# Attention phase: separate load semaphores and two-unit-ahead prefetch of the bias strips

A Trainium2 kernel in raw Bass, reviewed for correctness before it was run.

## The reference

~~~python
import numpy as np
import jax
import jax.numpy as jnp
def _softmax(x, axis=-1):
    return jax.nn.softmax(x, axis=axis)
def _gelu(x):
    return jax.nn.gelu(x, approximate=True)
def _silu(x):
    return jax.nn.silu(x)
def _sigmoid(x):
    return jax.nn.sigmoid(x)
def _layernorm(x, axis=-1, eps=1e-05):
    m = jnp.mean(x, axis=axis, keepdims=True)
    v = jnp.var(x, axis=axis, keepdims=True)
    return (x - m) / jnp.sqrt(v + eps)
def _scatter_add(tgt, idx, src, axis=0):
    return tgt.at[idx].add(src)
def _segment_sum(src, seg, n):
    return jax.ops.segment_sum(src, seg, n)
kernel_name = 'mk_macaron_d1_jaxref_r8_90b18b'
def setup_inputs(seed: int=0):
    np.random.seed(seed)
    _w = jnp.asarray
    def _L0_attn_setup():
        import math
        import jax, jax.numpy as jnp
        import numpy as np
        NUM_BUCKETS = 32
        MAX_DISTANCE = 128
        def relative_position_bucket(relative_position, num_buckets=NUM_BUCKETS, max_distance=MAX_DISTANCE):
            num_buckets = num_buckets // 2
            rel_buckets = (relative_position > 0).astype(jnp.int32) * num_buckets
            rp = jnp.abs(relative_position)
            max_exact = num_buckets // 2
            is_small = rp < max_exact
            rp_large = max_exact + (jnp.log(rp.astype(jnp.float32) / max_exact) / math.log(max_distance / max_exact) * (num_buckets - max_exact)).astype(jnp.int32)
            rp_large = jnp.minimum(rp_large, num_buckets - 1)
            return rel_buckets + jnp.where(is_small, rp, rp_large)
        def compute_bias(q_len, k_len, rel_bias_table):
            ctx = jnp.arange(q_len)[:, None]
            mem = jnp.arange(k_len)[None, :]
            buckets = relative_position_bucket(mem - ctx)
            bias = rel_bias_table[buckets]
            return jnp.transpose(bias, (2, 0, 1))[None]
        key = jax.random.key(seed)
        k1, k2, k3, k4 = jax.random.split(key, 4)
        B, N, E, H = (4, 256, 128, 16)
        x = jax.random.normal(k1, (B, N, E), dtype=jnp.float32)
        w_qkv = jax.random.normal(k2, (3 * E, E), dtype=jnp.float32) * E ** (-0.5)
        w_proj = jax.random.normal(k3, (E, E), dtype=jnp.float32) * E ** (-0.5)
        b_proj = jnp.zeros((E,), dtype=jnp.float32)
        rel_bias_table = jax.random.normal(k4, (NUM_BUCKETS, H), dtype=jnp.float32)
        return {'x': x, 'w_qkv': w_qkv, 'w_proj': w_proj, 'b_proj': b_proj, 'rel_bias_table': rel_bias_table}
    _L0_attn_in = _L0_attn_setup()
    def _L0_ffn_setup():
        import jax, jax.numpy as jnp
        import numpy as np
        B, N, D, H, E = (4, 128, 128, 16, 8)
        DK = D // H
        HID = 4 * D
        EPS = 1e-05
        def _layernorm(x, w, b):
            m = jnp.mean(x, axis=-1, keepdims=True)
            v = jnp.mean(jnp.square(x - m), axis=-1, keepdims=True)
            return (x - m) * jax.lax.rsqrt(v + EPS) * w + b
        def _msa(x, w_qkv, w_proj):
            b, n, d = x.shape
            qkv = (x @ w_qkv).reshape(b, n, 3, H, DK)
            q = qkv[:, :, 0].transpose(0, 2, 1, 3)
            k = qkv[:, :, 1].transpose(0, 2, 1, 3)
            v = qkv[:, :, 2].transpose(0, 2, 1, 3)
            attn = jnp.einsum('bhnd,bhmd->bhnm', q, k) * (1.0 / np.sqrt(DK))
            attn = jax.nn.softmax(attn, axis=-1)
            y = jnp.einsum('bhnm,bhmd->bhnd', attn, v)
            y = y.transpose(0, 2, 1, 3).reshape(b, n, d)
            return y @ w_proj
        def _moe_mlp(x, gate_w, gate_b, w1, w2):
            b, n, d = x.shape
            xf = x.reshape(b * n, d)
            logits = xf @ gate_w + gate_b
            one_hot = jax.nn.one_hot(jnp.argmax(logits, axis=-1), E, dtype=xf.dtype)
            h = jax.nn.gelu(jnp.einsum('td,edh->teh', xf, w1), approximate=True)
            y = jnp.einsum('teh,ehd->ted', h, w2)
            out = jnp.einsum('te,ted->td', one_hot, y)
            return out.reshape(b, n, d)
        key = jax.random.key(seed)
        ks = jax.random.split(key, 8)
        s = 0.02
        return {'x': jax.random.normal(ks[0], (B, N, D), jnp.float32), 'ln1_w': jnp.ones((D,), jnp.float32), 'ln1_b': jnp.zeros((D,), jnp.float32), 'w_qkv': jax.random.normal(ks[1], (D, 3 * D), jnp.float32) * s, 'w_proj': jax.random.normal(ks[2], (D, D), jnp.float32) * s, 'ln2_w': jnp.ones((D,), jnp.float32), 'ln2_b': jnp.zeros((D,), jnp.float32), 'gate_w': jax.random.normal(ks[3], (D, E), jnp.float32) * s, 'gate_b': jnp.zeros((E,), jnp.float32), 'w1': jax.random.normal(ks[4], (E, D, HID), jnp.float32) * s, 'w2': jax.random.normal(ks[5], (E, HID, D), jnp.float32) * s}
    _L0_ffn_in = _L0_ffn_setup()
    _d = {'L0_attn_x': _L0_attn_in['x'], 'L0_attn_w_qkv': _L0_attn_in['w_qkv'], 'L0_attn_w_proj': _L0_attn_in['w_proj'], 'L0_attn_b_proj': _L0_attn_in['b_proj'], 'L0_attn_rel_bias_table': _L0_attn_in['rel_bias_table'], 'L0_ffn_ln1_w': _L0_ffn_in['ln1_w'], 'L0_ffn_ln1_b': _L0_ffn_in['ln1_b'], 'L0_ffn_w_qkv': _L0_ffn_in['w_qkv'], 'L0_ffn_w_proj': _L0_ffn_in['w_proj'], 'L0_ffn_ln2_w': _L0_ffn_in['ln2_w'], 'L0_ffn_ln2_b': _L0_ffn_in['ln2_b'], 'L0_ffn_gate_w': _L0_ffn_in['gate_w'], 'L0_ffn_gate_b': _L0_ffn_in['gate_b'], 'L0_ffn_w1': _L0_ffn_in['w1'], 'L0_ffn_w2': _L0_ffn_in['w2']}
    _x0 = _d['L0_attn_x']
    _d['L0_attn_x'] = jax.random.normal(jax.random.fold_in(jax.random.key(seed), 1), (4, 1024, 128), dtype=_x0.dtype)
    del _x0
    return _d
def reference(L0_attn_x, L0_attn_w_qkv, L0_attn_w_proj, L0_attn_b_proj, L0_attn_rel_bias_table, L0_ffn_ln1_w, L0_ffn_ln1_b, L0_ffn_w_qkv, L0_ffn_w_proj, L0_ffn_ln2_w, L0_ffn_ln2_b, L0_ffn_gate_w, L0_ffn_gate_b, L0_ffn_w1, L0_ffn_w2):
    def _L0_attn_ref(x, w_qkv, w_proj, b_proj, rel_bias_table):
        import math
        import jax, jax.numpy as jnp
        import numpy as np
        NUM_BUCKETS = 32
        MAX_DISTANCE = 128
        def relative_position_bucket(relative_position, num_buckets=NUM_BUCKETS, max_distance=MAX_DISTANCE):
            num_buckets = num_buckets // 2
            rel_buckets = (relative_position > 0).astype(jnp.int32) * num_buckets
            rp = jnp.abs(relative_position)
            max_exact = num_buckets // 2
            is_small = rp < max_exact
            rp_large = max_exact + (jnp.log(rp.astype(jnp.float32) / max_exact) / math.log(max_distance / max_exact) * (num_buckets - max_exact)).astype(jnp.int32)
            rp_large = jnp.minimum(rp_large, num_buckets - 1)
            return rel_buckets + jnp.where(is_small, rp, rp_large)
        def compute_bias(q_len, k_len, rel_bias_table):
            ctx = jnp.arange(q_len)[:, None]
            mem = jnp.arange(k_len)[None, :]
            buckets = relative_position_bucket(mem - ctx)
            bias = rel_bias_table[buckets]
            return jnp.transpose(bias, (2, 0, 1))[None]
        B, N, C = x.shape
        H = rel_bias_table.shape[1]
        D = C // H
        scale = D ** (-0.5)
        qkv = x @ w_qkv.T
        qkv = qkv.reshape(B, N, 3, H, D)
        q, k, v = (jnp.transpose(qkv, (2, 0, 3, 1, 4))[i] for i in range(3))
        scores = jnp.einsum('bhqd,bhkd->bhqk', q, k) * scale
        scores = scores + compute_bias(N, N, rel_bias_table)
        attn = jax.nn.softmax(scores, axis=-1)
        out = jnp.einsum('bhqk,bhkd->bhqd', attn, v)
        out = jnp.transpose(out, (0, 2, 1, 3)).reshape(B, N, C)
        out = out @ w_proj.T + b_proj
        return out
    def _L0_ffn_ref(x, ln1_w, ln1_b, w_qkv, w_proj, ln2_w, ln2_b, gate_w, gate_b, w1, w2):
        import jax, jax.numpy as jnp
        import numpy as np
        B, N, D, H, E = (4, 128, 128, 16, 8)
        DK = D // H
        HID = 4 * D
        EPS = 1e-05
        def _layernorm(x, w, b):
            m = jnp.mean(x, axis=-1, keepdims=True)
            v = jnp.mean(jnp.square(x - m), axis=-1, keepdims=True)
            return (x - m) * jax.lax.rsqrt(v + EPS) * w + b
        def _msa(x, w_qkv, w_proj):
            b, n, d = x.shape
            qkv = (x @ w_qkv).reshape(b, n, 3, H, DK)
            q = qkv[:, :, 0].transpose(0, 2, 1, 3)
            k = qkv[:, :, 1].transpose(0, 2, 1, 3)
            v = qkv[:, :, 2].transpose(0, 2, 1, 3)
            attn = jnp.einsum('bhnd,bhmd->bhnm', q, k) * (1.0 / np.sqrt(DK))
            attn = jax.nn.softmax(attn, axis=-1)
            y = jnp.einsum('bhnm,bhmd->bhnd', attn, v)
            y = y.transpose(0, 2, 1, 3).reshape(b, n, d)
            return y @ w_proj
        def _moe_mlp(x, gate_w, gate_b, w1, w2):
            b, n, d = x.shape
            xf = x.reshape(b * n, d)
            logits = xf @ gate_w + gate_b
            one_hot = jax.nn.one_hot(jnp.argmax(logits, axis=-1), E, dtype=xf.dtype)
            h = jax.nn.gelu(jnp.einsum('td,edh->teh', xf, w1), approximate=True)
            y = jnp.einsum('teh,ehd->ted', h, w2)
            out = jnp.einsum('te,ted->td', one_hot, y)
            return out.reshape(b, n, d)
        x = x + _msa(_layernorm(x, ln1_w, ln1_b), w_qkv, w_proj)
        x = x + _moe_mlp(_layernorm(x, ln2_w, ln2_b), gate_w, gate_b, w1, w2)
        return x
    x = L0_attn_x
    x = x + 0.5 * _L0_ffn_ref(_layernorm(x, axis=-1), L0_ffn_ln1_w, L0_ffn_ln1_b, L0_ffn_w_qkv, L0_ffn_w_proj, L0_ffn_ln2_w, L0_ffn_ln2_b, L0_ffn_gate_w, L0_ffn_gate_b, L0_ffn_w1, L0_ffn_w2)
    x = x + _L0_attn_ref(_layernorm(x, axis=-1), L0_attn_w_qkv, L0_attn_w_proj, L0_attn_b_proj, L0_attn_rel_bias_table)
    x = x + 0.5 * _L0_ffn_ref(_layernorm(x, axis=-1), L0_ffn_ln1_w, L0_ffn_ln1_b, L0_ffn_w_qkv, L0_ffn_w_proj, L0_ffn_ln2_w, L0_ffn_ln2_b, L0_ffn_gate_w, L0_ffn_gate_b, L0_ffn_w1, L0_ffn_w2)
    return x
_drawn_inputs = setup_inputs
def setup_inputs(seed=0):
    import zlib
    import numpy as np
    out = dict(_drawn_inputs(seed))
    spreads = {'L0_attn_b_proj': (0.0, 0.1),
     'L0_ffn_ln1_w': (1.0, 0.6),
     'L0_ffn_ln1_b': (0.0, 0.8),
     'L0_ffn_ln2_w': (1.0, 0.6),
     'L0_ffn_ln2_b': (0.0, 2.0),
     'L0_ffn_gate_b': (0.0, 0.304)}
    factors = {'L0_ffn_w_qkv': 8.0,
     'L0_ffn_w_proj': 8.0,
     'L0_attn_rel_bias_table': 3.091,
     'L0_ffn_gate_w': 2.694}
    for name, (base, spread) in spreads.items():
        noise = np.random.default_rng([zlib.crc32(name.encode()), seed]).standard_normal(out[name].shape)
        drawn = base * np.exp(spread * noise) if base else spread * noise
        out[name] = jnp.asarray(drawn.astype(out[name].dtype))
    for name, factor in factors.items():
        out[name] = (out[name] * factor).astype(out[name].dtype)
    return out
~~~

## The kernel before

This version passed the check below.

Parts that the change does not touch are left out, as marked.

~~~python
from contextlib import ExitStack
import numpy as np
import concourse.bass as bass
from concourse import mybir
F32 = mybir.dt.float32
BF16 = mybir.dt.bfloat16
I32 = mybir.dt.int32
ALU = mybir.AluOpType
ACT = mybir.ActivationFunctionType
AX = mybir.AxisListType
P = 128
B, N, C, H = 4, 1024, 128, 16
D = C // H
TILES = B * N // P
GROUPS = TILES // 4
QUADS = H // 4
UNITS = B * QUADS
KT = N // P
HALF = 512
PARTS = 6
SPLIT_ROWS = PARTS * D
MAX_ROWS = 3
STEPS = KT - 1
FAR_ROWS = 3 * STEPS
FAR_AT = 96
MAX_AT = FAR_AT + FAR_ROWS
SCALE = float(D) ** -0.5
EPS = 1e-5
E, HID = 8, 4 * C
MT = TILES + E - 1
BUCKETS = 32
RELS = 2 * N
STRIP = N + 7 * P
MARGIN = 96
NEAR = MARGIN + P + MARGIN
VW = 32
SPLIT_Q = (0, 1, 2, 0, 1, 0)
SPLIT_K = (0, 0, 0, 1, 1, 2)
EXP_STEPS = 2 * KT * 4
MAX_TILES = 2 * 4 * KT
MAX_START = 8
HEADS_JOB = 6
MAXED_FROM = 4096
FREE = 1
SEMAPHORES = 64
MAX_JOB = 10
class Core:
    def sem(self, name):
        self.used += 1
        return self.pool[self.used - 1]
# ... lines 51 to 58 left out
def build(nc, x, out, w, consts):
    with ExitStack() as ctx:
        def sb(name, shape, dt=F32):
            return ctx.enter_context(nc.sbuf_tensor(name, shape, dt))
        def dram(name, shape, dt=F32):
            return nc.dram_tensor(name, shape, dt, kind="Internal").ap()
        k = Core()
        k.w, k.consts = w, consts
        k.pool = [ctx.enter_context(nc.semaphore(f"signal{i}")) for i in range(SEMAPHORES)]
        k.used = 0
        k.passed = ctx.enter_context(nc.semaphore("passed"))
        k.indirect = {n: [ctx.enter_context(nc.semaphore(f"{s}{n}")) for s in ("scattered", "gathered")]
# ... lines 71 to 80 left out
        k.psum = [ctx.enter_context(nc.psum_tensor(f"bank{i}", [P, 512], F32)) for i in range(8)]
# ... lines 82 to 93 left out
        for n, mid in enumerate((False, True, False)):
            wt = w["mid"] if mid else w["ffn"]
            with ExitStack() as scope:
                k.sb = lambda name, shape, dt=F32, n=n, scope=scope: scope.enter_context(
                    nc.sbuf_tensor(f"{name}_{n}", shape, dt))
                phase_project(nc, k, n, wt, mid)
            with ExitStack() as scope:
                k.sb = lambda name, shape, dt=F32, n=n, scope=scope: scope.enter_context(
                    nc.sbuf_tensor(f"{name}_{n}", shape, dt))
                phase_attention(nc, k, n, mid)
            with ExitStack() as scope:
                k.sb = lambda name, shape, dt=F32, n=n, scope=scope: scope.enter_context(
                    nc.sbuf_tensor(f"{name}_{n}", shape, dt))
                if mid:
                    phase_output(nc, k, n, wt, None)
                else:
                    route = phase_output(nc, k, n, wt, w["ffn"])
                    phase_route(nc, k, n, route)
                    phase_experts(nc, k, n, route)
        phase_store(nc, k, out)
def phase_init(nc, k, x):
    c = k.consts
    loaded, prep = k.sem("init_loaded"), k.sem("init_prep")
    zeroed, bias_mm, bias_sb = k.sem("init_zero"), k.sem("bias_mm"), k.sem("bias_sb")
    chain, stored, steps_in = k.sem("bias_chain"), k.sem("init_stored"), k.sem("steps_rows_in")
    by_rel, expanded = k.sem("bias_by_rel"), k.sem("bias_expanded")
    with (
        nc.sbuf_tensor("zeros", [P, 2048], F32) as zeros,
        nc.sbuf_tensor("onehot", [BUCKETS, 2, RELS], F32) as onehot,
        nc.sbuf_tensor("table", [BUCKETS, H], F32) as table,
        nc.sbuf_tensor("bias", [H, 2, RELS], F32) as bias,
        nc.sbuf_tensor("bias_rest", [H, RELS], F32) as rest,
        nc.sbuf_tensor("bias_parts", [H, 4, RELS], BF16) as parts,
        nc.sbuf_tensor("far_parts", [H, 3, P], BF16) as far,
        nc.sbuf_tensor("steps", [FAR_ROWS, N], F32) as steps,
        nc.sbuf_tensor("steps_b", [FAR_ROWS, N], BF16) as steps_b,
        nc.Block() as block,
    ):
        @block.sync
        def _(sp):
# ... lines 134 to 152 left out
            sp.wait_ge(by_rel, 4 * 16)
            for q in range(QUADS):
                sp.dma_start(k.strips[q].rearrange("p j c -> j p c"), bass.AP(
                    k.strip_dram.tensor, q * 4 * RELS + P,
                    [[RELS, 4], [-1, P], [1, STRIP]])).then_inc(expanded, 16)
                for s in range(3):
                    sp.dma_start(k.nears[q, :, :, s, :].rearrange("p j c -> j p c"), bass.AP(
                        k.near_dram.tensor, (s * H + q * 4) * RELS + N - MARGIN,
                        [[RELS, 4], [-1, P], [1, NEAR]])).then_inc(expanded, 16)
# ... lines 162 to 171 left out
            sp.wait_ge(stored, (3 + STEPS) * 16)
            sp.wait_ge(expanded, QUADS * 4 * 16)
        @block.tensor
        def _(pe):
# ... lines 176 to 216 left out
    k.clear(nc)
def phase_project(nc, k, n, wt, mid):
    sem = lambda name: k.sem(f"{name}{n}")
    weights_in, stats, rstd_ready = sem("p_weights"), sem("p_stats"), sem("p_rstd")
    link_sem, normed, turned, turned_sb = sem("p_chain"), sem("p_normed"), sem("p_turned"), sem("p_turned_sb")
    projected, copied, high, rest_ready = sem("p_projected"), sem("p_copied"), sem("p_high"), sem("p_rest")
    middle, split, resid = sem("p_middle"), sem("p_split"), sem("p_resid")
    stored = [sem(f"p_stored{p}") for p in range(2)]
    pads, shifted = sem("p_pads"), sem("p_shifted")
    wq = k.sb("w_qkv", [P, 3, C])
    aff = k.sb("ln1_affine", [P, 2])
# ... lines 228 to 236 left out
    vp = [k.sb(f"p_v{p}", [P, 4, H, VW]) for p in range(2)]
    norms = 1 if mid else 2
    dmas = 2 * PARTS + 1
    links = 2 * norms - 1
    with nc.Block() as block:
        @block.sync
        def _(sp):
            sp.dma_start(wq[:, :, :], wt["qkv"]).then_inc(weights_in, 16)
            if mid:
                sp.dma_start(b_proj[:, :], wt["b_proj"].partition_broadcast(P)).then_inc(weights_in, 16)
            else:
                sp.dma_start(aff[:, :], wt["ln1"]).then_inc(weights_in, 16)
            with sp.Fori(0, GROUPS // 2) as i:
                for p in range(2):
                    g = i * 2 + p
                    half = bass.ds(p * 512, 512)
                    sp.wait_ge(split, g + 1)
                    sp.sem_inc(k.passed, 1)
                    for r in range(PARTS):
                        sp.dma_start(k.q_dram[bass.ds(i, 1), r * D:(r + 1) * D, :, half].rearrange(
                            "o d h n -> (o d h) n"), part[p][:, SPLIT_Q[r], 0, :]).then_inc(stored[p], 16)
                        sp.dma_start(k.k_dram[bass.ds(i, 1), r * D:(r + 1) * D, :, half].rearrange(
                            "o d h n -> (o d h) n"), part[p][:, SPLIT_K[r], 1, :]).then_inc(stored[p], 16)
                    sp.dma_start(k.v_dram[bass.ds(i, 1), p * 4:p * 4 + 4, :, :].rearrange(
                        "o t p v -> p (o t) v"), vp[p][:, :, :, :].rearrange("p t h v -> p t (h v)")
                    ).then_inc(stored[p], 16)
# ... lines 263 to 266 left out
        def _(pool):
# ... lines 268 to 273 left out
            with pool.Fori(0, GROUPS // 2) as i:
                for p in range(2):
                    g = i * 2 + p
                    for s in range(norms):
                        pool.wait_ge(stats, g * norms + s + 1)
                        pool.sem_inc(k.passed, 1)
                        pool.tensor_scalar(rstd[p][:, :], mv[p][:, :, 1], EPS, None,
                                           op0=ALU.add).then_inc(shifted, 1)
                        pool.wait_ge(shifted, g * norms + s + 1)
                        pool.tensor_tensor(rstd[p][:, :], rstd[p][:, :], k.minus_half[:, :],
                                           op=ALU.pow).then_inc(rstd_ready, 1)
                    if mid:
                        for t in range(4):
                            pool.tensor_tensor(k.z[:, bass.ds(g * 4 + t, 1), :].rearrange("p o c -> p (o c)"),
                                               k.x[:, bass.ds(g * 4 + t, 1), :].rearrange("p o c -> p (o c)"),
                                               b_proj[:, :], op=ALU.add).then_inc(resid, 1)
        @block.vector
        def _(dve):
            def tile(t, g, n):
                return t[:, bass.ds(g * 4 + n, 1), :].rearrange("p o c -> p (o c)")
            def statistics(g, p, s, src):
                for t in range(4):
                    last = dve.bn_stats(st[p][:, t, :], src(t))
                last.then_inc(link_sem, 1)
                dve.wait_ge(link_sem, g * links + 2 * s + 1)
                dve.sem_inc(k.passed, 1)
                for t in range(4):
                    last = dve.bn_aggr(mv[p][:, t, :], st[p][:, t, :])
# ... lines 302 to 308 left out
            def begin(g, p):
                statistics(g, p, 0, lambda t: tile(k.x, g, t))
                if not mid:
                    normalise(g, p, 0, lambda t: tile(k.x, g, t), lambda t: tile(k.z, g, t)).then_inc(link_sem, 1)
                    dve.wait_ge(link_sem, g * links + 2)
                    dve.sem_inc(k.passed, 1)
                    statistics(g, p, 1, lambda t: tile(k.z, g, t))
            def end(g, p):
                src = k.x if mid else k.z
                normalise(g, p, norms - 1, lambda t: tile(src, g, t), lambda t: yn[p][:, t, :]).then_inc(normed, 1)
            def split_group(g, p, following):
                if following:
# ... lines 321 to 327 left out
                dve.tensor_tensor(part[p][:, 2, :, :], rest[p][:, :, :], part[p][:, 1, :, :],
                                  op=ALU.subtract).then_inc(split, 1)
            if not mid:
                for p in range(2):
                    dve.memset(k.qst[p][FAR_AT:P, :, :], 0.0)
# ... lines 333 to 360 left out
        def _(act):
            act.wait_ge(weights_in, 32)
            for p in range(2):
                act.sem_inc(stored[p], FREE)
            act.wait_ge(pads, 4)
            with act.Fori(0, GROUPS // 2) as i:
                for p in range(2):
                    g = i * 2 + p
                    act.wait_ge(turned, g + 1)
                    if mid:
                        act.activation(yt[p][:, :], k.psum[2 * p][:, :], ACT.Copy).then_inc(turned_sb, 1)
                    else:
                        act.activation(yt[p][:, :], k.psum[2 * p][:, :], ACT.Identity, bias=aff[:, 1:2],
                                       scale=aff[:, 0:1]).then_inc(turned_sb, 1)
                    act.wait_ge(projected, g + 1)
                    act.activation(qk[p][:, 0, :], k.psum[4 + 2 * p][:, :], ACT.Copy, scale=SCALE)
                    act.activation(qk[p][:, 1, :], k.psum[5 + 2 * p][:, :], ACT.Copy).then_inc(copied, 1)
                    act.wait_ge(stored[p], i * (dmas * 16) + FREE)
                    act.wait_ge(copied, g + 1)
                    act.activation(part[p][:, 0, :, :], qk[p][:, :, :], ACT.Copy).then_inc(high, 1)
                    act.activation(vp[p][:, :, :, 0:D],
                                   k.psum[2 * p + 1][:, :].rearrange("p (t h d) -> p t h d", t=4, d=D),
                                   ACT.Copy)
                    act.wait_ge(rest_ready, g + 1)
                    act.activation(part[p][:, 1, :, :], rest[p][:, :, :], ACT.Copy).then_inc(middle, 1)
    k.clear(nc)
def unit_schedule():
    order, max_mm = [], 0
    for s in range(EXP_STEPS):
        half, at = divmod(s, EXP_STEPS // 2)
        if at == HEADS_JOB:
            order.append(("heads", half))
        if at == MAX_JOB:
            order.append(("turn_max", half))
        order.append(("exp", s))
        if s >= MAX_START:
            due = (s + 1 - MAX_START) * MAX_TILES // (EXP_STEPS - MAX_START)
            while max_mm < due:
                order.append(("max", max_mm))
                max_mm += 1
    return order
def phase_attention(nc, k, n, mid):
    sem = lambda name: k.sem(f"{name}{n}")
    staged, v_in = sem("a_staged"), sem("a_v_in")
    scores, maxed, turned_max = sem("a_scores"), sem("a_maxed"), sem("a_turned_max")
    row_maxed = sem("a_row_maxed")
    max_read, max_parts, max_out, max_rows = sem("a_max_read"), sem("a_max_parts"), sem("a_max_out"), sem("a_max_rows")
    pool_chain = sem("a_pool_chain")
    scores_t, exps, pv, heads_done = sem("a_scores_t"), sem("a_exps"), sem("a_pv"), sem("a_heads_done")
    heads_sb, heads_turned, recips, heads_out = sem("a_heads_sb"), sem("a_heads_turned"), sem("a_recips"), sem("a_heads_out")
    id_b_ready = sem("a_idb")
    probs = k.sb("probs", [P, 8, HALF])
    heads_t = k.sb("heads_t", [P, HALF])
    maxes = [k.sb(f"maxes{p}", [P, 2, 16, 2]) for p in range(2)]
    row_max = k.sb("row_max", [P, 16])
    neg = k.sb("neg_max", [16, P])
    neg_rest = k.sb("neg_rest", [16, P])
    neg_parts = k.sb("neg_parts", [16, 3, P], BF16)
    recip = k.sb("recip", [P, 4, 4])
    ident_b = k.sb("ident_b", [P, P], BF16)
    if mid:
        strips = [k.sb(f"strips{p}", [P, 4, STRIP], BF16) for p in range(2)]
        near = [k.sb(f"near{p}", [P, 4, 3, NEAR], BF16) for p in range(2)]
        biased = k.sb("biased", [P, 2, HALF], BF16)
    exp_bank, max_bank = k.psum[0:3], k.psum[3:6]
    heads_bank, misc = k.psum[6], k.psum[7]
    LOADS = (5 if mid else 2) * 16
    v_loads = 16
    def load_unit(sp, u, p):
        b, quad = u // QUADS, u % QUADS
        one = lambda v: bass.ds(v, 1)
        heads = bass.ds(quad * 4, 4)
        for dst, src in ((k.qst, k.q_dram), (k.kst, k.k_dram)):
            sp.dma_start(dst[p][0:SPLIT_ROWS, :, :], src[one(b), :, heads, :].rearrange("o r h n -> (o r) h n")
                         ).then_inc(staged, 16)
        if mid:
            sp.dma_start(k.qst[p][FAR_AT:FAR_AT + FAR_ROWS, :, :], k.far_dram[:, heads, :]).then_inc(staged, 16)
            sp.dma_start(strips[p][:, :, :], k.strips[one(quad), :, :, :].rearrange("o p j c -> (o p) j c")
                         ).then_inc(staged, 16)
            sp.dma_start(near[p][:, :, :, :], k.nears[one(quad), :, :, :, :].rearrange("o p j s c -> (o p) j s c")
                         ).then_inc(staged, 16)
        sp.dma_start(k.vst[p][:, :, :], k.v_dram[one(b), :, :, bass.ds(quad * (4 * VW), 4 * VW)].rearrange(
            "o t p v -> p (o t) v")).then_inc(v_in, 16)
    def carry_max(sp, u, half, p):
        sp.wait_ge(max_parts, u * 2 + half + 1)
        sp.sem_inc(k.passed, 1)
        sp.dma_start(k.max_dram, neg_parts[:, :, :]).then_inc(max_out, 16)
        sp.wait_ge(max_out, u * 32 + half * 16 + 16)
        src = k.max_dram.rearrange("(j t) s c -> s j t c", t=4)
        for j in range(4):
            sp.dma_start(k.qst[p][MAX_AT:MAX_AT + MAX_ROWS, j, half * HALF:(half + 1) * HALF].rearrange(
                "r (t c) -> r t c", t=4), src[:, j, :, :]).then_inc(max_rows, 16)
        sp.wait_ge(max_rows, (u * 2 + half + 1) * 64)
        sp.sem_inc(k.passed, 1)
    def pool_parts(pool, u, half):
        base = u * 6 + half * 3
        pool.wait_ge(max_read, u * 2 + half + 1)
        if not (isinstance(u, int) and u * 2 + half == 0):
            pool.wait_ge(max_rows, (u * 2 + half) * 64)
            pool.sem_inc(k.passed, 1)
        pool.tensor_copy(neg_parts[:, 0, :], neg[:, :]).then_inc(pool_chain, 1)
        pool.wait_ge(pool_chain, base + 1)
        pool.tensor_tensor(neg_rest[:, :], neg[:, :], neg_parts[:, 0, :], op=ALU.subtract).then_inc(pool_chain, 1)
        pool.wait_ge(pool_chain, base + 2)
        pool.sem_inc(k.passed, 1)
        pool.tensor_copy(neg_parts[:, 1, :], neg_rest[:, :]).then_inc(pool_chain, 1)
        pool.wait_ge(pool_chain, base + 3)
        pool.tensor_tensor(neg_parts[:, 2, :], neg_rest[:, :], neg_parts[:, 1, :],
                           op=ALU.subtract).then_inc(max_parts, 1)
    def last_user(n):
        return n - 3 if n >= 3 else (-1, -3, -2)[n]
    def max_place(tile):
        half, rest = divmod(tile, MAX_TILES // 2)
        row, chunk = divmod(rest, 2)
        j, qt = divmod(row, 4)
        return half, row, j, half * 4 + qt, slice(chunk * HALF, (chunk + 1) * HALF), chunk
    def pe_max(pe, u, p, tile):
        half, row, j, qtile, keys, chunk = max_place(tile)
        if not (isinstance(u, int) and u * MAX_TILES + tile < 3):
            pe.wait_ge(maxed, u * MAX_TILES + last_user(tile) + 1 + MAXED_FROM)
        if tile == 0:
            pe.wait_ge(staged, u * LOADS + LOADS)
        pe.matmul(max_bank[tile % 3][:, :], k.qst[p][0:FAR_AT, j, qtile * P:(qtile + 1) * P],
                  k.kst[p][0:FAR_AT, j, keys], start=True, stop=True).then_inc(scores, 1)
    def dve_max(dve, u, p, tile):
        half, row, j, qtile, keys, chunk = max_place(tile)
        bank = max_bank[tile % 3]
        dst = maxes[p][:, half, row, chunk:chunk + 1]
        if mid:
            if not (isinstance(u, int) and u * MAX_TILES + tile < 2):
                dve.wait_ge(maxed, u * MAX_TILES + tile - 1 + MAXED_FROM)
                dve.sem_inc(k.passed, 1)
            dve.wait_ge(scores, u * MAX_TILES + tile + 1)
            dve.sem_inc(k.passed, 1)
            first = (KT - 1 - qtile) * P + chunk * HALF
            dve.tensor_tensor_reduce(out=biased[:, tile % 2, :], in0=bank[:, :],
                                     in1=strips[p][:, j, first:first + HALF],
                                     scale=1.0, scalar=-3.0e38, op0=ALU.add, op1=ALU.max,
                                     accum_out=dst).then_inc(maxed, 1)
        else:
            dve.wait_ge(scores, u * MAX_TILES + tile + 1)
            dve.reduce_max(dst, bank[:, :], AX.X).then_inc(maxed, 1)
        if row == 15 and chunk:
            if not (isinstance(u, int) and u * 2 + half == 0):
                dve.wait_ge(turned_max, u * 2 + half)
            dve.wait_ge(maxed, u * MAX_TILES + tile + 1 + MAXED_FROM)
            dve.tensor_tensor(row_max[:, :], maxes[p][:, half, :, 0], maxes[p][:, half, :, 1],
                              op=ALU.max).then_inc(row_maxed, 1)
    def pe_turn_max(pe, u, half, p):
        pe.wait_ge(row_maxed, u * 2 + half + 1)
        if not (isinstance(u, int) and u == 0):
            pe.wait_ge(heads_out, u * 2 + half - 1)
        pe.wait_ge(id_b_ready, 1)
        pe.transpose(misc[0:16, 0:P], row_max[:, :], k.ident[:, :]).then_inc(turned_max, 1)
    def dve_turn_max(dve, u, half):
        dve.wait_ge(turned_max, u * 2 + half + 1)
        if not (isinstance(u, int) and u * 2 + half == 0):
            dve.wait_ge(max_parts, u * 2 + half)
        dve.tensor_scalar(neg[:, :], misc[0:16, 0:P], -1.0, None, op0=ALU.mult).then_inc(max_read, 1)
    def pe_exp(pe, u, p, s):
        half, rest = divmod(s, EXP_STEPS // 2)
        kt, j = divmod(rest, 4)
        if not (isinstance(u, int) and u == 0 and s < 3):
            pe.wait_ge(exps, u * EXP_STEPS + last_user(s) + 1)
        if rest == 0:
            pe.wait_ge(max_rows, (u * 2 + half + 1) * 64)
        if s == 0:
            pe.wait_ge(v_in, u * v_loads + v_loads)
        pe.wait_ge(id_b_ready, 1)
        bank = exp_bank[s % 3]
        lo, hi = max(kt * P - MARGIN, half * HALF), min(kt * P + P + MARGIN, (half + 1) * HALF)
        biased_cols = mid and hi > lo
        mm_ = pe.matmul(bank[:, :], k.kst[p][:, j, kt * P:(kt + 1) * P],
                        k.qst[p][:, j, half * HALF:(half + 1) * HALF],
                        start=True, stop=not biased_cols)
        if biased_cols:
            for part in range(3):
                c0 = lo - (kt * P - MARGIN)
                mm_ = pe.matmul(bank[:, lo - half * HALF:hi - half * HALF], ident_b[:, :],
                                near[p][:, j, part, c0:c0 + hi - lo], start=False, stop=part == 2)
        mm_.then_inc(scores_t, 1)
    def pe_pv(pe, u, p, half, kt):
        pe.wait_ge(exps, u * EXP_STEPS + (half * KT + kt) * 4 + 4)
        if kt == 0 and not (isinstance(u, int) and u * 2 + half == 0):
            pe.wait_ge(heads_sb, u * 2 + half)
        pe.wait_ge(id_b_ready, 1)
        for j in range(4):
            last = pe.matmul(heads_bank[32 * j:32 * j + VW, :], k.vst[p][:, kt, j * VW:(j + 1) * VW],
                             probs[:, (kt % 2) * 4 + j, :], start=kt == 0, stop=kt == KT - 1)
        last.then_inc(pv, 1)
    def pe_heads(pe, hh):
        pe.wait_ge(heads_sb, hh + 1)
        pe.wait_ge(max_read, min(hh + 2, 2 * UNITS) if isinstance(hh, int) else hh + 2)
        pe.wait_ge(id_b_ready, 1)
        for t in range(4):
            last = pe.transpose(misc[:, t * P:(t + 1) * P], heads_t[:, t * P:(t + 1) * P], k.ident[:, :])
        last.then_inc(heads_turned, 1)
    def dve_heads(dve, hh, tile0, quad):
        turned = misc[:, :].rearrange("p (t j d) -> p t j d", t=4, d=VW)
        dve.wait_ge(heads_turned, hh + 1)
        dve.reciprocal(recip[:, :, :], turned[:, :, :, D]).then_inc(recips, 1)
        dve.wait_ge(recips, hh + 1)
        dve.tensor_tensor(k.heads[:, bass.ds(tile0, 4), bass.ds(quad * (4 * D), 4 * D)].rearrange(
            "p t (j d) -> p t j d", d=D), turned[:, :, :, 0:D],
            recip[:, :, :].unsqueeze(3).to_broadcast([P, 4, 4, D]), op=ALU.mult).then_inc(heads_out, 1)
    def act_exp(act, u, s):
        half, rest = divmod(s, EXP_STEPS // 2)
        kt, j = divmod(rest, 4)
        act.wait_ge(scores_t, u * EXP_STEPS + s + 1)
        if j == 0 and not (isinstance(u, int) and u * 16 + half * KT + kt < 2):
            act.wait_ge(pv, u * 16 + half * KT + kt - 1)
        act.activation(probs[:, (kt % 2) * 4 + j, :], exp_bank[s % 3][:, :], ACT.Exp).then_inc(exps, 1)
    def act_heads(act, hh):
        act.wait_ge(pv, hh * KT + KT)
        if not (isinstance(hh, int) and hh == 0):
            act.wait_ge(heads_turned, hh)
        act.activation(heads_t[:, :], heads_bank[:, :], ACT.Copy).then_inc(heads_sb, 1)
    order = unit_schedule()
    def prev_place(u, half):
        pu, ph = (u, 0) if half else (u - 1, 1)
        return (pu // QUADS) * KT + ph * 4, pu % QUADS
    def pe_unit(pe, u, p, first, last):
        for kind, v in order:
            if kind == "exp":
                pe_exp(pe, u, p, v)
                half, kt = divmod(v // 4, KT)
                if v % 4 == 3 and kt > 0:
                    pe_pv(pe, u, p, half, kt - 1)
                if v % 32 == 1 and half == 1:
                    pe_pv(pe, u, p, 0, KT - 1)
                elif v % 32 == 1 and not first:
                    pe_pv(pe, u - 1, 1 - p, 1, KT - 1)
            elif kind == "max" and not last:
                pe_max(pe, u + 1, 1 - p, v)
            elif kind == "heads" and not (first and v == 0):
                pe_heads(pe, u * 2 + v - 1)
            elif kind == "turn_max":
                if v == 0:
                    pe_turn_max(pe, u, 1, p)
                elif not last:
                    pe_turn_max(pe, u + 1, 0, 1 - p)
    def dve_unit(dve, u, p, first, last):
        for kind, v in order:
            if kind == "max" and not last:
                dve_max(dve, u + 1, 1 - p, v)
            elif kind == "heads" and not (first and v == 0):
                tile0, quad = prev_place(u, v)
                dve_heads(dve, u * 2 + v - 1, tile0, quad)
            elif kind == "turn_max":
                if v == 0:
                    dve_turn_max(dve, u, 1)
                elif not last:
                    dve_turn_max(dve, u + 1, 0)
    def act_unit(act, u, first):
        for s in range(EXP_STEPS):
            if s % 32 == 4 and not (first and s == 4):
                act_heads(act, u * 2 + s // 32 - 1)
            act_exp(act, u, s)
    def sp_unit(sp, u, p, last):
        if not last:
            if not (isinstance(u, int) and u == 0):
                sp.wait_ge(pv, u * (2 * KT))
                sp.sem_inc(k.passed, 1)
            load_unit(sp, u + 1, 1 - p)
        carry_max(sp, u, 1, p)
        if not last:
            carry_max(sp, u + 1, 0, 1 - p)
    def pool_unit(pool, u, last):
        pool_parts(pool, u, 1)
        if not last:
            pool_parts(pool, u + 1, 0)
    def units(eng, body):
        body(0, 0, True, False)
        body(1, 1, False, False)
        with eng.Fori(1, UNITS // 2 - 1) as i:
            body(i * 2, 0, False, False)
            body(i * 2 + 1, 1, False, False)
        body(UNITS - 2, 0, False, False)
        body(UNITS - 1, 1, False, True)
    with nc.Block() as block:
        @block.sync
        def _(sp):
            load_unit(sp, 0, 0)
            carry_max(sp, 0, 0, 0)
            units(sp, lambda u, p, first, last: sp_unit(sp, u, p, last))
        @block.gpsimd
        def _(pool):
            pool_parts(pool, 0, 0)
            units(pool, lambda u, p, first, last: pool_unit(pool, u, last))
        @block.scalar
        def _(act):
            act.activation(ident_b[:, :], k.ident[:, :], ACT.Copy).then_inc(id_b_ready, 1)
            units(act, lambda u, p, first, last: act_unit(act, u, first))
            act_heads(act, UNITS * 2 - 1)
        @block.tensor
        def _(pe):
            for t in range(MAX_TILES):
                pe_max(pe, 0, 0, t)
                if t == MAX_TILES // 2 + 2:
                    pe_turn_max(pe, 0, 0, 0)
            units(pe, lambda u, p, first, last: pe_unit(pe, u, p, first, last))
            pe_pv(pe, UNITS - 1, 1, 1, KT - 1)
            pe.wait_ge(heads_out, UNITS * 2 - 1)
            pe_heads(pe, UNITS * 2 - 1)
        @block.vector
        def _(dve):
            dve.sem_inc(maxed, MAXED_FROM)
            for t in range(MAX_TILES):
                dve_max(dve, 0, 0, t)
                if t == MAX_TILES // 2 + 2:
                    dve_turn_max(dve, 0, 0)
            units(dve, lambda u, p, first, last: dve_unit(dve, u, p, first, last))
            dve_heads(dve, UNITS * 2 - 1, TILES - 4, QUADS - 1)
    k.clear(nc)
def phase_output(nc, k, n, wt, moe):
    pair = lambda name: [k.sem(f"{name}{n}_{p}") for p in range(2)]
    weights_in = k.sem("o_weights")
    heads_in, turned, turned_sb, projected, added = (pair(s) for s in (
        "o_heads_in", "o_turned", "o_turned_sb", "o_projected", "o_added"))
# ... lines 680 to 683 left out
    if moe:
# ... lines 685 to 696 left out
        route.aff = aff
    n_weights = 4 if moe else 1
    def group(t, g):
        return t[:, bass.ds(g * 4, 4), :]
    with nc.Block() as block:
        @block.sync
# ... lines 703 to 716 left out
        def _(pool):
            def fetch(i, p, g):
                pool.wait_ge(turned[p], i + FREE)
                pool.sem_inc(k.passed, 1)
                pool.tensor_copy(hs[p][:, :, :], group(k.heads, g)).then_inc(heads_in[p], 1)
            def step(i, p, g, last):
                if not last:
                    fetch(i + p, 1 - p, g + 1)
                if moe:
                    pool.wait_ge(stats[p], i + 1)
                    pool.sem_inc(k.passed, 1)
                    pool.tensor_scalar(rstd[p][:, :], mv[p][:, :, 1], EPS, None,
                                       op0=ALU.add).then_inc(shifted[p], 1)
# ... lines 730 to 732 left out
                    pool.wait_ge(normed[p], i + 1)
                    pool.sem_inc(k.passed, 1)
                    pool.tensor_copy(group(k.zn, g), zs[p][:, :, :]).then_inc(kept[p], 1)
            for p in range(2):
                pool.sem_inc(turned[p], FREE)
            fetch(0, 0, 0)
            pairs(pool, step)
        @block.tensor
        def _(pe):
            def project(i, p):
# ... lines 743 to 749 left out
                pe.wait_ge(turned_sb[p], i + 1)
                pe.wait_ge(logits_out[p] if moe else added[p], i + FREE)
                for t in range(4):
                    last = pe.matmul(bank_o[:, t * P:(t + 1) * P], ht[p][:, t * P:(t + 1) * P],
# ... lines 754 to 769 left out
            for p in range(2):
                pe.sem_inc(logits_out[p] if moe else added[p], FREE)
                if moe:
                    pe.sem_inc(normed_t[p], FREE)
            pe.wait_ge(weights_in, n_weights * 16)
            project(0, 0)
# ... lines 776 to 792 left out
        def _(dve):
            def logits(i, p, g):
                dve.wait_ge(gated[p], i + 1)
                for t in range(4):
                    last = dve.tensor_tensor(
                        route.logits[:, bass.ds(g * 4 + t, 1), :].rearrange("p o e -> p (o e)"),
                        k.psum[2 + p][:, t * E:(t + 1) * E], gate_b[:, :], op=ALU.add)
                last.then_inc(logits_out[p], 1)
            def step(i, p, g, last, first=False):
                bank = k.psum[2 + p]
                new = k.z if moe else k.x
                dve.wait_ge(projected[p], i + 1)
                dve.tensor_tensor(group(new, g), group(k.z, g), bank[:, :].rearrange("p (t c) -> p t c", t=4),
                                  op=ALU.add).then_inc(added[p], 1)
                if not moe:
                    return
                z_tile = lambda t: k.z[:, bass.ds(g * 4 + t, 1), :].rearrange("p o c -> p (o c)")
                dve.wait_ge(added[p], i + 1)
                dve.sem_inc(k.passed, 1)
                for t in range(4):
                    bns = dve.bn_stats(st[p][:, t, :], z_tile(t))
                bns.then_inc(bn[p], 1)
                dve.wait_ge(bn[p], i + 1)
                dve.sem_inc(k.passed, 1)
                for t in range(4):
                    agg = dve.bn_aggr(mv[p][:, t, :], st[p][:, t, :])
# ... lines 819 to 830 left out
            if moe:
                for p in range(2):
                    dve.sem_inc(turned_n[p], FREE)
                    dve.sem_inc(kept[p], FREE)
            for p in range(2):
                step(0, p, p, False, first=True)
# ... lines 837 to 843 left out
def phase_route(nc, k, n, route):
    consts_in, chain = k.sem("r_consts"), k.sem("r_chain")
    chosen, counted = k.sem("r_chosen"), k.sem("r_counted")
    route.rows = k.sb("rows", [P, TILES], I32)
    route.expert = k.sb("tile_expert", [1, MT], I32)
# ... lines 849 to 918 left out
def phase_experts(nc, k, n, route):
    SLOTS = 3
    slots = lambda name: [k.sem(f"{name}{n}_{r}") for r in range(SLOTS)]
    weights_in, summed = k.sem("m_weights"), k.sem("m_summed")
    tiles_in, turned, turned_sb, stored = (k.sem(f"{s}{n}") for s in ("m_in", "m_turned", "m_turned_sb", "m_stored"))
    scattered, gathered = k.indirect[n]
    w1_taken, hidden, gelu, down, out_sb = (slots(s) for s in (
# ... lines 926 to 939 left out
    def expert_of(eng, i, r):
        return eng.value_load(route.expert[0:1, bass.ds(i * SLOTS + r, 1)], min_val=0, max_val=E - 1)
    with nc.Block() as block:
        @block.sync
        def _(sp):
            def load(i):
                sp.dma_start(y[:, :, :], by_tile(k.sorted)[:, bass.ds(i * SLOTS, SLOTS), :]).then_inc(tiles_in, 16)
            def store(i):
                for r in range(SLOTS):
                    sp.wait_ge(out_sb[r], i + 1 + FREE)
                sp.sem_inc(k.passed, 1)
                sp.dma_start(by_tile(k.moved)[:, bass.ds(i * SLOTS, SLOTS), :], osb[:, :, :]).then_inc(stored, 16)
            sp.dma_start(w1[:, :, :], k.w["ffn"]["w1"].rearrange("e p h -> p e h")).then_inc(weights_in, 16)
            sp.dma_start(w2[:, :, :], k.w["ffn"]["w2"].rearrange("e (q p) c -> p (e q) c", p=P)
# ... lines 954 to 1073 left out
def kernel(**inputs):
# ... lines 1075 to 1084 left out
    steps = np.tile((np.arange(N)[None, :] >= P * (np.arange(STEPS)[:, None] + 1)).astype(np.float32), (3, 1))
# ... lines 1086 to 1099 left out
    ins = {name: nc.dram_tensor(f"in_{name}", v.shape, F32, kind="ExternalInput").ap() for name, v in arrays.items()}
    out = nc.dram_tensor("out", (B, N, C), F32, kind="ExternalOutput").ap()
# ... lines 1102 to 1110 left out
~~~

## The change

The loads of an attention unit are split by consumer, so that each engine waits only for what it reads. `staged` now covers only q, k and the far rows. `near` and v move to `exp_staged`, which the first exp matmul of a unit waits for, and the large bias strips get their own semaphore, `strips_in`, on which the Vector engine waits. The strips for unit u+2 are loaded as soon as unit u's maxima have been carried out, which takes about 2 MB off the path to each unit's first score matmul.

~~~diff
--- before.py
+++ after.py
@@ -400,9 +400,9 @@
                 max_mm += 1
     return order
 def phase_attention(nc, k, n, mid):
     sem = lambda name: k.sem(f"{name}{n}")
-    staged, v_in = sem("a_staged"), sem("a_v_in")
+    staged, exp_staged, strips_in = sem("a_staged"), sem("a_exp_staged"), sem("a_strips_in")
     scores, maxed, turned_max = sem("a_scores"), sem("a_maxed"), sem("a_turned_max")
     row_maxed = sem("a_row_maxed")
     max_read, max_parts, max_out, max_rows = sem("a_max_read"), sem("a_max_parts"), sem("a_max_out"), sem("a_max_rows")
     pool_chain = sem("a_pool_chain")
@@ -423,10 +423,10 @@
         near = [k.sb(f"near{p}", [P, 4, 3, NEAR], BF16) for p in range(2)]
         biased = k.sb("biased", [P, 2, HALF], BF16)
     exp_bank, max_bank = k.psum[0:3], k.psum[3:6]
     heads_bank, misc = k.psum[6], k.psum[7]
-    LOADS = (5 if mid else 2) * 16
-    v_loads = 16
+    LOADS = (3 if mid else 2) * 16
+    EXP_LOADS = (2 if mid else 1) * 16
     def load_unit(sp, u, p):
         b, quad = u // QUADS, u % QUADS
         one = lambda v: bass.ds(v, 1)
         heads = bass.ds(quad * 4, 4)
@@ -434,14 +434,16 @@
             sp.dma_start(dst[p][0:SPLIT_ROWS, :, :], src[one(b), :, heads, :].rearrange("o r h n -> (o r) h n")
                          ).then_inc(staged, 16)
         if mid:
             sp.dma_start(k.qst[p][FAR_AT:FAR_AT + FAR_ROWS, :, :], k.far_dram[:, heads, :]).then_inc(staged, 16)
-            sp.dma_start(strips[p][:, :, :], k.strips[one(quad), :, :, :].rearrange("o p j c -> (o p) j c")
-                         ).then_inc(staged, 16)
             sp.dma_start(near[p][:, :, :, :], k.nears[one(quad), :, :, :, :].rearrange("o p j s c -> (o p) j s c")
-                         ).then_inc(staged, 16)
+                         ).then_inc(exp_staged, 16)
         sp.dma_start(k.vst[p][:, :, :], k.v_dram[one(b), :, :, bass.ds(quad * (4 * VW), 4 * VW)].rearrange(
-            "o t p v -> p (o t) v")).then_inc(v_in, 16)
+            "o t p v -> p (o t) v")).then_inc(exp_staged, 16)
+    def load_strips(sp, u, p):
+        quad = u % QUADS
+        sp.dma_start(strips[p][:, :, :], k.strips[bass.ds(quad, 1), :, :, :].rearrange("o p j c -> (o p) j c")
+                     ).then_inc(strips_in, 16)
     def carry_max(sp, u, half, p):
         sp.wait_ge(max_parts, u * 2 + half + 1)
         sp.sem_inc(k.passed, 1)
         sp.dma_start(k.max_dram, neg_parts[:, :, :]).then_inc(max_out, 16)
@@ -486,8 +488,11 @@
         half, row, j, qtile, keys, chunk = max_place(tile)
         bank = max_bank[tile % 3]
         dst = maxes[p][:, half, row, chunk:chunk + 1]
         if mid:
+            if tile == 0:
+                dve.wait_ge(strips_in, u * 16 + 16)
+                dve.sem_inc(k.passed, 1)
             if not (isinstance(u, int) and u * MAX_TILES + tile < 2):
                 dve.wait_ge(maxed, u * MAX_TILES + tile - 1 + MAXED_FROM)
                 dve.sem_inc(k.passed, 1)
             dve.wait_ge(scores, u * MAX_TILES + tile + 1)
@@ -524,9 +529,9 @@
             pe.wait_ge(exps, u * EXP_STEPS + last_user(s) + 1)
         if rest == 0:
             pe.wait_ge(max_rows, (u * 2 + half + 1) * 64)
         if s == 0:
-            pe.wait_ge(v_in, u * v_loads + v_loads)
+            pe.wait_ge(exp_staged, u * EXP_LOADS + EXP_LOADS)
         pe.wait_ge(id_b_ready, 1)
         bank = exp_bank[s % 3]
         lo, hi = max(kt * P - MARGIN, half * HALF), min(kt * P + P + MARGIN, (half + 1) * HALF)
         biased_cols = mid and hi > lo
@@ -622,8 +627,10 @@
                 sp.wait_ge(pv, u * (2 * KT))
                 sp.sem_inc(k.passed, 1)
             load_unit(sp, u + 1, 1 - p)
         carry_max(sp, u, 1, p)
+        if mid and not (isinstance(u, int) and u + 2 >= UNITS):
+            load_strips(sp, u + 2, p)
         if not last:
             carry_max(sp, u + 1, 0, 1 - p)
     def pool_unit(pool, u, last):
         pool_parts(pool, u, 1)
@@ -640,8 +647,11 @@
     with nc.Block() as block:
         @block.sync
         def _(sp):
             load_unit(sp, 0, 0)
+            if mid:
+                load_strips(sp, 0, 0)
+                load_strips(sp, 1, 1)
             carry_max(sp, 0, 0, 0)
             units(sp, lambda u, p, first, last: sp_unit(sp, u, p, last))
         @block.gpsimd
         def _(pool):
~~~

## The check

The check is the build for the chip, then a run in the instruction-level simulator with its race detector on. The run must end, and the outputs must be finite and agree with the reference within bounds. The ways it can end:

A. it passes
B. a data race: two accesses to the same memory (SBUF, PSUM or DRAM) that nothing orders, a PSUM bank conflict among them
C. a semaphore race: a wait that different increments can meet, or an increment or clear that is not ordered with a wait and can change what the wait sees
D. deadlock or hang: instructions wait on each other for ever, whether the build finds the cycle, the simulator stops, or the run times out
E. NaN or inf turns up in an output or on the way
F. wrong values: finite, but they differ from the reference by more than the check allows
G. a read of memory that was never written or still holds another tile's data, or an access out of bounds
H. the build refuses the kernel: no space, an operand or instruction that the hardware rules do not allow, or a check of the builder such as low-precision accumulation
I. the chip stops the program with an error

## The review, before the run

**Buffer reuse of `strips[p]`.** `load_strips(sp, u + 2, p)` overwrites the buffer that unit u read, and it follows `carry_max(sp, u, 1, p)`. That call waits for `max_parts >= u*2+2`. The chain behind this value is Pool's parts, `max_read`, `dve_turn_max(u, 1)`, `turned_max`, `row_maxed`, and the Vector wait on `maxed` for tile 63. Every read of `strips[p]` for unit u is therefore finished, and u+2 has the same parity. Safe.

**Trips.** The prologue loads units 0 and 1, bodies 0 and 1 load 2 and 3, and the loop (u = 2..13) loads 4..15. Units 14 and 15 skip. That is 16 loads, 256 in total, and the last wait is `15*16+16 = 256`. Safe.

**`staged`.** Three DMAs in mid phases and two otherwise match `LOADS`. The max matmuls read rows 0..95. The far rows are read by the exp matmuls, after the same engine's earlier `staged` wait. Safe.

**`exp_staged`.** Two DMAs in mid phases and one otherwise match `EXP_LOADS`. `near` is read only from `pe_exp`, after the s == 0 wait. Buffer reuse is still guarded by `pv >= u*16`.

For u = 0, SP issues `load_unit(1)` with no ordering against PE's first `exp_staged` wait. The old `v_in` had the same looseness and passed. There the first load had probably landed long before the second was issued.

**`strips_in`, steady state.** The schedule puts `("max", 0)` after exp 8 and `turn_max` before exp 10. `dve_turn_max(u, 1)` thus follows the Vector wait for unit u+1's strips. SP issues the load for u+2 only after that turn, so one load at most is outstanding against a wait. Safe.

**`strips_in`, start of the mid phase.** SP issues these back to back:

`load_strips(sp, 0, 0)`
`load_strips(sp, 1, 1)`

Both add 16 to the same semaphore and nothing separates them. The Vector engine waits for `strips_in >= 0*16+16 = 16` before tile 0, while 32 can arrive from two unordered transfers.

The Trainium skill's DMA page, "DMA: Bandwidth & Descriptors", says each engine of a DMA posts its own +1. It says two in-flight DMAs on one semaphore can fill a count before the first has landed, and asks for one semaphore per in-flight slot. Eight engines finishing both loads would give 16 while the other eight still owe their share of `strips[0]`.

Queue order on SP does not cure this, and the `scores` wait no longer covers strips. This is the place that deserves the least trust. Only the first wait is ambiguous, since unit 1's wait of 32 needs both loads. `phase_project` avoids the same trouble with `stored[p]`, one semaphore per parity.

**Deadlock.** SP gains only a non-blocking DMA between two carries. The new Vector wait depends on loads issued before the first carry or after unit u-2's carry. No cycle found.

**Resources.** The phase uses 21 of 64 semaphores. No SBUF or PSUM is added, and bank use is unchanged.

**Indices and numerics.** `quad = u % QUADS` is the old expression, the strip slices are unchanged and the arithmetic is untouched.

**End of phase.** All strips loads are waited for by the Vector engine before the block ends, so `k.clear` meets no late increment.

The doubt that remains is whether the detector treats DMAs of one SP queue as ordered. The tolerated `v_in` pattern hints that it might. The strips loads really do overlap, however, and the wait threshold lies between them.

Chances: A 38%, B 5%, C 50%, D 2%, E 1%, F 1%, G 1%, H 1%, I 1%.

Forecast: C.

## The result

The version failed with a semaphore race.

~~~text
SemaphoreRace: DVE (I-14707) waits for semaphore $102 signal2 >= 16, which can be met by SP (I-9008) (incremented it to 16) and also by SP (I-9009) (incremented it to 32): on hardware the wait may pass after either.
~~~

## The repair

A later version passed the same check. Against the failing version:

~~~diff
--- before.py
+++ after.py
@@ -395,19 +395,20 @@
         order.append(("exp", s))
         if s >= MAX_START:
             due = (s + 1 - MAX_START) * MAX_TILES // (EXP_STEPS - MAX_START)
             while max_mm < due:
                 order.append(("max", max_mm))
                 max_mm += 1
     return order
 def phase_attention(nc, k, n, mid):
     sem = lambda name: k.sem(f"{name}{n}")
-    staged, exp_staged, strips_in = sem("a_staged"), sem("a_exp_staged"), sem("a_strips_in")
+    staged, exp_staged = sem("a_staged"), sem("a_exp_staged")
+    strips_in = [sem(f"a_strips_in{p}") for p in range(2)]
     scores, maxed, turned_max = sem("a_scores"), sem("a_maxed"), sem("a_turned_max")
     row_maxed = sem("a_row_maxed")
     max_read, max_parts, max_out, max_rows = sem("a_max_read"), sem("a_max_parts"), sem("a_max_out"), sem("a_max_rows")
     pool_chain = sem("a_pool_chain")
     scores_t, exps, pv, heads_done = sem("a_scores_t"), sem("a_exps"), sem("a_pv"), sem("a_heads_done")
     heads_sb, heads_turned, recips, heads_out = sem("a_heads_sb"), sem("a_heads_turned"), sem("a_recips"), sem("a_heads_out")
     id_b_ready = sem("a_idb")
     probs = k.sb("probs", [P, 8, HALF])
     heads_t = k.sb("heads_t", [P, HALF])
@@ -436,19 +437,19 @@
         if mid:
             sp.dma_start(k.qst[p][FAR_AT:FAR_AT + FAR_ROWS, :, :], k.far_dram[:, heads, :]).then_inc(staged, 16)
             sp.dma_start(near[p][:, :, :, :], k.nears[one(quad), :, :, :, :].rearrange("o p j s c -> (o p) j s c")
                          ).then_inc(exp_staged, 16)
         sp.dma_start(k.vst[p][:, :, :], k.v_dram[one(b), :, :, bass.ds(quad * (4 * VW), 4 * VW)].rearrange(
             "o t p v -> p (o t) v")).then_inc(exp_staged, 16)
     def load_strips(sp, u, p):
         quad = u % QUADS
         sp.dma_start(strips[p][:, :, :], k.strips[bass.ds(quad, 1), :, :, :].rearrange("o p j c -> (o p) j c")
-                     ).then_inc(strips_in, 16)
+                     ).then_inc(strips_in[p], 16)
     def carry_max(sp, u, half, p):
         sp.wait_ge(max_parts, u * 2 + half + 1)
         sp.sem_inc(k.passed, 1)
         sp.dma_start(k.max_dram, neg_parts[:, :, :]).then_inc(max_out, 16)
         sp.wait_ge(max_out, u * 32 + half * 16 + 16)
         src = k.max_dram.rearrange("(j t) s c -> s j t c", t=4)
         for j in range(4):
             sp.dma_start(k.qst[p][MAX_AT:MAX_AT + MAX_ROWS, j, half * HALF:(half + 1) * HALF].rearrange(
                 "r (t c) -> r t c", t=4), src[:, j, :, :]).then_inc(max_rows, 16)
@@ -484,19 +485,19 @@
             pe.wait_ge(staged, u * LOADS + LOADS)
         pe.matmul(max_bank[tile % 3][:, :], k.qst[p][0:FAR_AT, j, qtile * P:(qtile + 1) * P],
                   k.kst[p][0:FAR_AT, j, keys], start=True, stop=True).then_inc(scores, 1)
     def dve_max(dve, u, p, tile):
         half, row, j, qtile, keys, chunk = max_place(tile)
         bank = max_bank[tile % 3]
         dst = maxes[p][:, half, row, chunk:chunk + 1]
         if mid:
             if tile == 0:
-                dve.wait_ge(strips_in, u * 16 + 16)
+                dve.wait_ge(strips_in[p], (u - p) * 8 + 16)
                 dve.sem_inc(k.passed, 1)
             if not (isinstance(u, int) and u * MAX_TILES + tile < 2):
                 dve.wait_ge(maxed, u * MAX_TILES + tile - 1 + MAXED_FROM)
                 dve.sem_inc(k.passed, 1)
             dve.wait_ge(scores, u * MAX_TILES + tile + 1)
             dve.sem_inc(k.passed, 1)
             first = (KT - 1 - qtile) * P + chunk * HALF
             dve.tensor_tensor_reduce(out=biased[:, tile % 2, :], in0=bank[:, :],
                                      in1=strips[p][:, j, first:first + HALF],
~~~

## Why

The fault is in the start of the mid attention phase, where SP issues these two lines back to back:

`load_strips(sp, 0, 0)`
`load_strips(sp, 1, 1)`

In the failing version both DMAs end with `.then_inc(strips_in, 16)`, on one semaphore. The first fills `strips[0]` and the second fills `strips[1]`. SP waits for nothing between them.

On the Vector side, `dve_max(dve, 0, 0, 0)` meets `dve.wait_ge(strips_in, u * 16 + 16)` with u = 0, so it waits for 16. The second load's issue depends on no Vector wait of this phase, because `carry_max(sp, 0, 0, 0)`, the first thing SP does that depends on the Vector engine, comes after both loads. The semaphore can therefore go from 0 to 32 while this wait is pending.

The message matches this reading. `strips_in` is the third semaphore that `phase_attention` takes, which fits `signal2`. The waiter is DVE with threshold 16. The two increments come from adjacent SP instructions and bring the value to 16 and to 32.

The later waits are not ambiguous even on one semaphore. In `unit_schedule`, tile 0 of the next unit's maxima follows exp 8, since due = 1 * 64 // 56 = 1, and `turn_max` precedes exp 10. So DVE passes the wait for unit u+1's strips before `dve_turn_max(dve, u, 1)`. That call leads through `max_read` and `max_parts` to `carry_max(sp, u, 1, p)`, and only then is the load for u+2 issued. Unit 1's wait of 32 needs both opening loads in full. The fault is thus confined to the first wait.

The repair makes `strips_in` a list of two, increments `strips_in[p]`, and waits for `(u - p) * 8 + 16`. Units 0 and 1 both wait for 16, each on its own semaphore; units 2 and 3 wait for 32; units 14 and 15 wait for 128, which is eight loads of 16 on each.

On one semaphore, load u+2 is issued only after `max_parts >= u * 2 + 2`, and that follows every Vector read of unit u's strips and so the wait for unit u. At most one load per semaphore is outstanding against a wait. This cures the fault rather than silencing the check: the count now names one transfer.

All three changed places belong to the repair. The line that now holds only `staged, exp_staged` is just the declaration split in two.

One thing stays open. In `exp_staged`, SP issues `load_unit(sp, 1, 1)` without waiting for PE's first `exp_staged` wait to pass, and the repaired version passes with that unchanged, as `v_in` did before. There SP goes through `carry_max(sp, 0, 0, 0)` between the two loads. The evidence does not show by which rule the checker accepts it.

## On a chip

Yes, it could do harm on a chip. The Trainium skill's "DMA: Bandwidth & Descriptors" says the engines of a DMA each post their own +1, and that early completions of a second DMA on the same semaphore can meet a wait before the first has landed. The Vector engine could then read parts of `strips[0]` that are not loaded yet; by the code these feed only the row maxima used as the softmax shift, so moderately wrong values might cancel while garbage could overflow, and no chip run shows which.

## The review in hindsight

The review forecast the right letter and named the two `load_strips` calls. The deciding step was to set the wait's threshold beside the possible value: "The Vector engine waits for `strips_in >= 0*16+16 = 16` before tile 0, while 32 can arrive from two unordered transfers." It also worked out that only the first wait is ambiguous, and pointed to `stored[p]`, one semaphore per parity, which is the form the repair took.

The weak step was to let the "tolerated `v_in` pattern" support a 38% chance of a pass. The two cases differ in the printed code. Between the loads on `v_in` SP goes through `carry_max(sp, 0, 0, 0)`, which waits several times; between the two strips loads it waits for nothing. The review noted itself that in the old case the first load had probably landed long before, so that case said little about two transfers issued together.

## What to carry to other kernels

When a prefetch is deepened so that two DMAs are in flight before the first wait, check the prologue apart from the steady state: list every increment that can land before the first wait passes and compare the sum with its threshold. If the sum exceeds the threshold and the issuing engine waits for nothing between the loads, one cure is to give each in-flight buffer its own semaphore and count the loads per parity. Issuing both DMAs from one queue does not order their increments against the wait.
